# Output stage rebuilt on 64-by-64 array tiles with two PSUM buffers, whole-image stores, covariance issued once per piece, and a smaller sample for the centring shift

A Trainium2 kernel in raw Bass, reviewed for correctness before it was run.

## The reference

~~~python
import numpy as np
import jax
import jax.numpy as jnp
def _softmax(x, axis=-1):
    return jax.nn.softmax(x, axis=axis)
def _gelu(x):
    return jax.nn.gelu(x, approximate=True)
def _silu(x):
    return jax.nn.silu(x)
def _sigmoid(x):
    return jax.nn.sigmoid(x)
def _layernorm(x, axis=-1, eps=1e-05):
    m = jnp.mean(x, axis=axis, keepdims=True)
    v = jnp.var(x, axis=axis, keepdims=True)
    return (x - m) / jnp.sqrt(v + eps)
def _scatter_add(tgt, idx, src, axis=0):
    return tgt.at[idx].add(src)
def _segment_sum(src, seg, n):
    return jax.ops.segment_sum(src, seg, n)
kernel_name = 'mk_conv_seq_d1_conv_nchw512_r2_243efe'
def setup_inputs(seed: int=0):
    np.random.seed(seed)
    _w = jnp.asarray
    def _rec_inputs():
        import jax
        import jax.numpy as jnp
        _gk = jax.random.key(seed)
        x = -9.26e-05 + 0.9999 * jax.random.normal(jax.random.fold_in(_gk, 1), (32, 256, 48, 48), jnp.float32)
        return x
    x = _rec_inputs()
    def _L0_conv_setup():
        import jax, jax.numpy as jnp
        import numpy as np
        G = 32
        EPS = 1e-05
        N_ITER = 10
        def isqrt_newton_schulz(A, num_iters):
            B, dim, _ = A.shape
            normA = jnp.linalg.norm(A.reshape(B, -1), axis=1)[:, None, None]
            Y = A / normA
            I = jnp.eye(dim, dtype=A.dtype)[None]
            Z = jnp.broadcast_to(I, A.shape)
            for _ in range(num_iters):
                T = 0.5 * (3.0 * I - Z @ Y)
                Y = Y @ T
                Z = T @ Z
            return Z / jnp.sqrt(normA)
        key = jax.random.key(seed)
        kx, kw, kb = jax.random.split(key, 3)
        x = jax.random.normal(kx, (32, 256, 48, 48), dtype=jnp.float32)
        weight1 = jnp.eye(G, dtype=jnp.float32)[None] + 0.01 * jax.random.normal(kw, (1, G, G), dtype=jnp.float32)
        bias1 = 0.01 * jax.random.normal(kb, (1, G, 1), dtype=jnp.float32)
        return {'x': x, 'weight1': weight1, 'bias1': bias1}
    _L0_conv_all = _L0_conv_setup()
    _L0_conv_in = {k: v for k, v in _L0_conv_all.items() if k in ('weight1', 'bias1')}
    del _L0_conv_all
    return {'x': x, 'L0_conv_weight1': _L0_conv_in['weight1'], 'L0_conv_bias1': _L0_conv_in['bias1']}
def reference(x, L0_conv_weight1, L0_conv_bias1):
    import jax
    import jax.numpy as jnp
    def _L0_conv_ref(x, weight1, bias1):
        import jax, jax.numpy as jnp
        import numpy as np
        G = 32
        EPS = 1e-05
        N_ITER = 10
        def isqrt_newton_schulz(A, num_iters):
            B, dim, _ = A.shape
            normA = jnp.linalg.norm(A.reshape(B, -1), axis=1)[:, None, None]
            Y = A / normA
            I = jnp.eye(dim, dtype=A.dtype)[None]
            Z = jnp.broadcast_to(I, A.shape)
            for _ in range(num_iters):
                T = 0.5 * (3.0 * I - Z @ Y)
                Y = Y @ T
                Z = T @ Z
            return Z / jnp.sqrt(normA)
        N, C, H, W = x.shape
        x1 = x.reshape(N, C // G, G, H, W).transpose(0, 2, 1, 3, 4).reshape(N, G, -1)
        mean = x1.mean(-1, keepdims=True)
        xc = x1 - mean
        M = xc.shape[2]
        cov = xc @ xc.transpose(0, 2, 1) / M + EPS * jnp.eye(G, dtype=x.dtype)
        decorr = isqrt_newton_schulz(cov, N_ITER)
        y = weight1 @ decorr @ xc + bias1
        return y.reshape(N, G, C // G, H, W).transpose(0, 2, 1, 3, 4).reshape(N, C, H, W)
    def _gn(v, G=32, eps=1e-05):
        B_, C_, H_, W_ = v.shape
        g = v.reshape(B_, G, C_ // G, H_, W_)
        m = jnp.mean(g, axis=(2, 3, 4), keepdims=True)
        s = jnp.var(g, axis=(2, 3, 4), keepdims=True)
        return ((g - m) / jnp.sqrt(s + eps)).reshape(v.shape)
    def _ln_c(v, eps=1e-06):
        m = jnp.mean(v, axis=1, keepdims=True)
        s = jnp.var(v, axis=1, keepdims=True)
        return (v - m) / jnp.sqrt(s + eps)
    def _ln_t(v, eps=1e-05):
        m = jnp.mean(v, axis=-1, keepdims=True)
        s = jnp.var(v, axis=-1, keepdims=True)
        return (v - m) / jnp.sqrt(s + eps)
    def _to_tokens(v):
        B_, C_, H_, W_ = v.shape
        return v.reshape(B_, C_, H_ * W_).transpose(0, 2, 1)
    def _from_tokens(t, like):
        B_, C_, H_, W_ = like.shape
        return t.transpose(0, 2, 1).reshape(B_, C_, H_, W_)
    x = _L0_conv_ref(x, L0_conv_weight1, L0_conv_bias1)
    return x
_drawn_inputs = setup_inputs
def setup_inputs(seed=0):
    import zlib
    import numpy as np
    out = dict(_drawn_inputs(seed))
    spreads = {}
    factors = {'L0_conv_bias1': 5.583}
    for name, (base, spread) in spreads.items():
        noise = np.random.default_rng([zlib.crc32(name.encode()), seed]).standard_normal(out[name].shape)
        drawn = base * np.exp(spread * noise) if base else spread * noise
        out[name] = jnp.asarray(drawn.astype(out[name].dtype))
    for name, factor in factors.items():
        out[name] = (out[name] * factor).astype(out[name].dtype)
    return out
~~~

## The kernel before

This version passed the check below.

~~~python
from contextlib import ExitStack
import concourse.bass as bass
from concourse import mybir
FP32 = mybir.dt.float32
FP32R = mybir.dt.float32r
ALU = mybir.AluOpType
ACT = mybir.ActivationFunctionType
AX = mybir.AxisListType
IMAGES, CHANNELS, PIXELS = 32, 256, 48 * 48
G = 32
P = 128
BLOCKS = P // G
HALVES = CHANNELS // P
SAMPLES = CHANNELS // G * PIXELS
EPS = 1e-5
NEWTON = 10
PAIR = 2
PAIRS = IMAGES // PAIR
SLOTS = 8
PERIOD = SLOTS // PAIR
Q = PAIR * G
SHIFT_PIXELS = PIXELS // 2
PIECES = 3
PIECE = PIXELS // PIECES
IMAGE_PIECES = HALVES * PIECES
TILES = PIECE // G
TILE = G + 4
SHIFT_AT = 1
CENTRE_PARTS = 2
CENTRES = HALVES * CENTRE_PARTS
FILL = 2
BANK = 512
STRIPS = 4
SECTION = PIXELS // STRIPS
STRIP = SECTION // PIECES
GATHER, NORM, NEXT_0 = 0, 1, 2
FOLD = NEXT_0 + 1 + 2 * (NEWTON - 1)
SPREAD = FOLD + 1
STEPS = SPREAD + 1
ASIDE = NEXT_0 + 8
EXTRA = [int(ASIDE <= t < ASIDE + 4) for t in range(STEPS)]
DVE_OPS = [m + e for m, e in zip([4, 5] + [1] * (STEPS - 3) + [2], EXTRA)]
DVE_TOTAL = sum(DVE_OPS)
PLACES = [1, 2] + list(range(4, STEPS + 2))
FLAT = PAIR * IMAGE_PIECES
STEP_AT = {place: t for t, place in enumerate(PLACES)}
assert PLACES[-1] == 2 * FLAT
def works(*places):
    return [[(w[0], *map(int, w[1:].split("."))) for w in place.split()] for place in places]
BULK = works("", "T1.0", "T1.1", "", "T1.2", "T1.3 T1.4",
             "T1.5", "T1.6", "T1.7", "T1.8", "T1.9 E0", "T1.10",
             "T1.11 T2.0", "T2.1", "T2.2", "T2.3", "T2.4", "T2.5",
             "T2.6", "T2.7", "T2.8", "T2.9", "E1", "T2.10 T2.11")
CENTRE_AT = (1, 2, 3, 4)
FILL_SCALAR = {(0, 0): [(2, "sum")], (0, 1): [(2, (0, 1))], (0, 2): [(2, (2, 3))], (0, 3): [(3, "sum")],
               (1, 0): [(3, (0,))], (1, 1): [(3, (1,))], (1, 2): [(3, (2,))], (1, 3): [(3, (3,))],
               (1, 4): [(4, "sum")], (1, 5): [(4, (0, 1))], (1, 6): [(4, (2,))], (1, 7): [(4, (3,)), (5, "sum")],
               (1, 10): [(5, (0, 1))], (1, 11): [(5, (2, 3))]}
FILL_SHIFT = {(0, 2): 1, (0, 7): 2, (1, 0): 3, (1, 5): 4, (1, 10): 5}
C_COV, C_REST, C_OUTER, C_NORM = 0, G, G + 4, 2 * G + 4
C_PRODUCT, C_NEXT, C_SPREAD, C_OFFSET = 0, G, 2 * Q, 0
def dve_after(step):
    return sum(DVE_OPS[:step + 1])
def dve_needed(step):
    return dve_after(step - 1) - EXTRA[step - 1]
def whiten(nc, x, weight, bias, out):
    x_v = x.rearrange("n (h p) a b -> n p h (a b)", h=HALVES)
    out_v = out.rearrange("n (h b p) (j a) w -> n h j p b (a w)", h=HALVES, b=STRIPS, j=STRIPS)
    ctx = ExitStack()
    with ctx:
        def sb(name, shape, dt=FP32):
            return ctx.enter_context(nc.sbuf_tensor(name, shape, dt))
        def pb(name, shape):
            return ctx.enter_context(nc.psum_tensor(name, shape, FP32))
        def sem(name):
            return ctx.enter_context(nc.semaphore(name))
        xs = [sb(f"image{i}", [P, HALVES, PIXELS]) for i in range(SLOTS)]
        xt = [sb(f"transposed{i}", [P, TILES, TILE]) for i in range(IMAGE_PIECES)]
        junk = sb("junk", [P, SHIFT_PIXELS], mybir.dt.bfloat16)
        eye = sb("eye", [P, P])
        eye_col = sb("eye_col", [P, G])
        mean_col = sb("mean_col", [P, G])
        shift_mat = sb("shift_mat", [P, P])
        blocks = sb("blocks", [P, BLOCKS, G])
        pick = sb("pick", [Q, PAIR, BLOCKS, G])
        eps_eye = sb("eps_eye", [Q, G])
        eye15 = sb("eye15", [Q, G])
        w_nat = sb("w_nat", [P, G])
        w_t = sb("w_t", [P, G])
        b_col = sb("b_col", [P, 1])
        shift_sum = sb("shift_sum", [P, 2])
        shift = sb("shift", [P, 2])
        stats = sb("stats", [P, 2, PAIR, G + 1])
        d_col = sb("d_col", [Q, 1])
        d_mask = sb("d_mask", [Q, PAIR])
        outer = sb("outer", [Q, G])
        cov = sb("cov", [Q, G])
        cov_sq = sb("cov_sq", [Q, G])
        col_all = sb("col", [P, 11])
        col = col_all[0:Q, :]
        yz = sb("yz", [Q, 2, G])
        t_mat = sb("t_mat", [Q, G])
        folded = sb("folded", [Q, BLOCKS, G])
        apply_w = sb("apply_w", [P, 2, PAIR, G])
        y_bias = sb("y_bias", [P, 2, PAIR])
        credits = sb("credits", [P, 24])
        ROW, ROOT, RECIP, TWICE, HALF_RN, HALF_ROOT, RECIP2, QUOTIENT, RSQ = (col[:, i:i + 1] for i in range(9))
        cov_ps = pb("cov_ps", [P, 2, BANK])
        y_ps = pb("y_ps", [P, STRIPS, BANK])
        chain_ps = pb("chain_ps", [P, BANK])
        shift_ps = pb("shift_ps", [P, BANK])
        consts_in = sem("consts_in")
        first_in = sem("first_in")
        loaded = [[sem(f"loaded{i}_{h}") for h in range(HALVES)] for i in range(SLOTS)]
        stored = [[sem(f"stored{i}_{h}") for h in range(HALVES)] for i in range(SLOTS)]
        eye_ready = sem("eye_ready")
        setup_pool = sem("setup_pool")
        setup_dve = sem("setup_dve")
        shift_mat_ready = sem("shift_mat_ready")
        consts_ready = sem("consts_ready")
        summed = sem("summed")
        shift_ready = sem("shift_ready")
        shift_copied = sem("shift_copied")
        centred = sem("centred")
        transposed = sem("transposed")
        cov_done = sem("cov_done")
        cov_read = sem("cov_read")
        chain_pe = sem("chain_pe")
        chain_dve = sem("chain_dve")
        chain_act = sem("chain_act")
        y_done = sem("y_done")
        y_read = sem("y_read")
        block = ctx.enter_context(nc.Block())
        def exists(r, c):
            return not isinstance(r, int) or 0 <= c < PAIRS
        def image(r, c, i):
            return PAIR * PERIOD * r + PAIR * c + i
        def slot_of(c, i):
            return PAIR * (c % PERIOD) + i
        def later(c, i, d):
            return c + (i + d) // PAIR, (i + d) % PAIR
        def filling(r, c):
            return isinstance(r, int) and c < FILL
        def places(r, c):
            for f in range(FLAT):
                for m in range(2):
                    if f == 0 and m == 0:
                        t, pair = STEP_AT[2 * FLAT], c - 2
                    else:
                        t, pair = STEP_AT.get(2 * f + m), c - 1
                    yield f, m, t if exists(r, pair) else None, pair
        def output_at(c, f):
            pair, flat = (c - 2, f - 1) if f else (c - 3, FLAT - 1)
            return pair, flat // IMAGE_PIECES, flat % IMAGE_PIECES
        def phases(eng, phase):
            for c in range(PAIRS + 3):
                phase(0, c)
        @block.sync
        def _(sp):
            for n in range(SLOTS):
                for h in range(HALVES):
                    a = 0
                    if n == h == 0:
                        a = SHIFT_PIXELS
                        sp.dma_start(xs[n][:, h, 0:a], x_v[n, :, h, 0:a]).then_inc(first_in, 16)
                    sp.dma_start(xs[n][:, h, a:], x_v[n, :, h, a:]).then_inc(loaded[n][h], 16)
                if n == PAIR - 1:
                    for b in range(BLOCKS):
                        sp.dma_start(w_nat[G * b:G * (b + 1), :], weight[0]).then_inc(consts_in, 16)
                        sp.dma_start(b_col[G * b:G * (b + 1), :], bias[0]).then_inc(consts_in, 16)
            def store(n, h, q, strip):
                sp.wait_ge(y_read, IMAGE_PIECES * n + PIECES * h + q + 1 + 2)
                slot = xs[n % SLOTS][:, h, :].rearrange("p (b s) -> p b s", b=STRIPS)
                for j in range(STRIPS):
                    rows = slice(P // STRIPS * j, P // STRIPS * (j + 1))
                    sp.dma_start(out_v[n, h, j, :, :, strip], slot[rows, :, strip]).then_inc(stored[n % SLOTS][h], 16)
            def load_next(n, h):
                sp.wait_ge(stored[n % SLOTS][h], 16 * STRIPS * (n // SLOTS) + 16 * STRIPS)
                sp.dma_start(xs[n % SLOTS][:, h, :], x_v[n + SLOTS, :, h, :]).then_inc(loaded[n % SLOTS][h], 16)
            for n in range(IMAGES):
                for h in range(HALVES):
                    if n == IMAGES - 1:
                        for q in range(PIECES):
                            store(n, h, q, slice(STRIP * q, STRIP * (q + 1)))
                    else:
                        store(n, h, PIECES - 1, slice(0, SECTION))
                    before = HALVES * n + h - 1
                    if 0 <= before and before // HALVES + SLOTS < IMAGES:
                        load_next(before // HALVES, before % HALVES)
            for n in range(SLOTS):
                for h in range(HALVES):
                    stores = IMAGES // SLOTS + (PIECES - 1 if n == SLOTS - 1 else 0)
                    sp.wait_ge(stored[n][h], 16 * STRIPS * stores)
        @block.gpsimd
        def _(pool):
            nc.gpsimd.memset(eye[:], 0.0).then_inc(setup_pool, 1)
            pool.wait_ge(setup_pool, 1)
            nc.gpsimd.affine_select(out=eye[:], in_=eye[:], compare_op=ALU.not_equal, fill=1.0, base=0,
                                    pattern=[[-1, P]], channel_multiplier=1).then_inc(eye_ready, 1)
        @block.scalar
        def _(act):
            def sum_shift(r, c, i):
                n = image(r, c, i)
                if isinstance(n, int) and n == 0:
                    act.wait_ge(first_in, 16)
                else:
                    act.wait_ge(loaded[slot_of(c, i)][0], 16 * (r + c // PERIOD) + 16)
                nc.scalar.activation(junk[:], xs[slot_of(c, i)][:, 0, 0:SHIFT_PIXELS], ACT.Identity,
                                     accum_out=shift_sum[:, i:i + 1]).then_inc(summed, 1)
            def centre(r, c, i, k):
                n = image(r, c, i)
                h, o = k // CENTRE_PARTS, k % CENTRE_PARTS * (PIXELS // CENTRE_PARTS)
                if k == 0:
                    act.wait_ge(shift_ready, n + 1)
                    nc.scalar.copy(shift[:, i:i + 1], shift_ps[:, 0:1]).then_inc(shift_copied, 1)
                    act.wait_ge(shift_copied, n + 1 + 1)
                part = xs[slot_of(c, i)][:, h, o:o + PIXELS // CENTRE_PARTS]
                if not (isinstance(n, int) and n == k == 0):
                    act.wait_ge(loaded[slot_of(c, i)][h], 16 * (r + c // PERIOD) + 16)
                nc.scalar.activation(part, part, ACT.Identity, bias=shift[:, i:i + 1]).then_inc(centred, 1)
            def output(r, c, i, q):
                m = IMAGE_PIECES * image(r, c, i) + q
                if i == 0 and q == 0:
                    act.wait_ge(chain_dve, DVE_TOTAL * (PERIOD * r + c) + DVE_TOTAL)
                act.wait_ge(y_done, m + 1)
                slot = xs[slot_of(c, i)][:, q // PIECES, :].rearrange("p (b s) -> p b s", b=STRIPS)
                strip = slice(STRIP * (q % PIECES), STRIP * (q % PIECES + 1))
                nc.scalar.activation(slot[:, :, strip], y_ps[:, :, 0:STRIP], ACT.Identity,
                                     bias=y_bias[:, c % 2, i:i + 1]).then_inc(y_read, 1)
            def root(r, c, half):
                s = PERIOD * r + c
                if half:
                    act.wait_ge(chain_dve, DVE_TOTAL * s + dve_after(NORM))
                    nc.scalar.activation(HALF_ROOT, HALF_RN, ACT.Sqrt, scale=0.5).then_inc(chain_act, 1)
                else:
                    act.wait_ge(chain_pe, STEPS * s + NORM + 1)
                    nc.scalar.activation(ROOT, chain_ps[0:Q, C_NORM:C_NORM + 1], ACT.Sqrt).then_inc(chain_act, 1)
            def phase(r, c):
                for f in range(FLAT):
                    i, q = f // IMAGE_PIECES, f % IMAGE_PIECES
                    if f in (1, 2) and exists(r, c - 1):
                        root(r, c - 1, f == 2)
                    done = output_at(c, f)
                    if exists(r, done[0]):
                        output(r, *done)
                    ahead = later(c, i, 2)
                    if filling(r, c):
                        for n, what in FILL_SCALAR.get((c, f), []):
                            if what == "sum":
                                sum_shift(0, n // PAIR, n % PAIR)
                            else:
                                for k in what:
                                    centre(0, n // PAIR, n % PAIR, k)
                    elif exists(r, ahead[0]):
                        if q == 0:
                            sum_shift(r, *ahead)
                        for k, at in enumerate(CENTRE_AT):
                            if q == at:
                                centre(r, *ahead, k)
            for i in range(PAIR):
                sum_shift(0, 0, i)
                for k in range(CENTRES):
                    centre(0, 0, i, k)
            phases(act, phase)
        @block.vector
        def _(dve):
            done = [0]
            def then(ins):
                done[0] += 1
                ins.then_inc(setup_dve, 1)
                dve.wait_ge(setup_dve, done[0])
            dve.wait_ge(eye_ready, 1)
            for b in range(BLOCKS):
                rows = slice(G * b, G * (b + 1))
                then(nc.vector.tensor_copy(eye_col[rows, :], eye[rows, rows]))
            for b in range(BLOCKS):
                then(nc.vector.tensor_scalar(shift_mat[:, G * b:G * (b + 1)], eye_col[:],
                                             -1.0 / (BLOCKS * SHIFT_PIXELS), None, ALU.mult))
            ahead = [shift_copied, shift_mat_ready] + [cov_read, y_read] * 2 + [cov_done] * IMAGE_PIECES
            for i, free in enumerate(ahead):
                nc.vector.memset(credits[:, i:i + 1], 0.0).then_inc(free, 1)
            for padded in (col_all, blocks):
                then(nc.vector.memset(padded[:], 0.0))
            for b in range(BLOCKS):
                then(nc.vector.memset(blocks[G * b:G * (b + 1), b, :], 1.0))
            for tiles in xt:
                then(nc.vector.memset(tiles[:, :, G:G + 1], 1.0))
            def transpose(r, c, i, k):
                q, part = k // 2, k % 2
                h, o = q // PIECES, q % PIECES
                a = PIECE // 2 * part
                of_half = PIECE * o + a
                if of_half % (PIXELS // CENTRE_PARTS) == 0:
                    dve.wait_ge(centred, CENTRES * image(r, c, i) + CENTRE_PARTS * h + of_half // (PIXELS // CENTRE_PARTS) + 1)
                if part == 0:
                    dve.wait_ge(cov_done, IMAGE_PIECES * image(r, c, i) + q + 1)
                dst = xt[q][:, TILES // 2 * part:TILES // 2 * (part + 1), 0:G]
                nc.vector.transpose(dst, xs[slot_of(c, i)][:, h, of_half:of_half + PIECE // 2]).then_inc(transposed, 1)
            def covariance_out(r, c, i):
                n = image(r, c, i)
                dve.wait_ge(cov_done, IMAGE_PIECES * (n + 1) + IMAGE_PIECES)
                nc.vector.tensor_copy(stats[:, c % 2, i, :], cov_ps[:, i, 0:G + 1]).then_inc(cov_read, 1)
            def chain(r, c, t):
                s = PERIOD * r + c
                at = [dve_after(t - 1) if t else 0]
                dve.wait_ge(chain_pe, STEPS * s + t + 1)
                def link(ins):
                    at[0] += 1
                    ins.then_inc(chain_dve, 1)
                    dve.wait_ge(chain_dve, DVE_TOTAL * s + at[0])
                product = chain_ps[0:Q, C_PRODUCT:C_PRODUCT + G]
                following = chain_ps[0:Q, C_NEXT:C_NEXT + 2 * G].rearrange("p (m g) -> p m g", m=2)
                if t == GATHER:
                    link(nc.vector.tensor_copy(d_col[:], chain_ps[0:Q, C_REST:C_REST + 1]))
                    link(nc.vector.scalar_tensor_tensor(out=outer[:], in0=chain_ps[0:Q, C_OUTER:C_OUTER + G],
                                                        scalar=d_col[:, 0:1], in1=eps_eye[:],
                                                        op0=ALU.mult, op1=ALU.subtract))
                    link(nc.vector.scalar_tensor_tensor(out=cov[:], in0=chain_ps[0:Q, C_COV:C_COV + G], scalar=1.0,
                                                        in1=outer[:], op0=ALU.mult, op1=ALU.subtract))
                    link(nc.vector.scalar_tensor_tensor(out=cov_sq[:], in0=cov[:], scalar=1.0, in1=cov[:],
                                                        op0=ALU.mult, op1=ALU.mult, accum_out=ROW))
                elif t == NORM:
                    dve.wait_ge(chain_act, 2 * s + 1)
                    link(nc.vector.reciprocal(RECIP, ROOT))
                    link(nc.vector.scalar_tensor_tensor(out=TWICE, in0=chain_ps[0:Q, C_NORM:C_NORM + 1], scalar=RECIP,
                                                        in1=ROOT, op0=ALU.mult, op1=ALU.add))
                    link(nc.vector.reciprocal(HALF_RN, TWICE))
                    link(nc.vector.tensor_scalar(yz[:, 0, :], cov[:], HALF_RN, 2.0, ALU.mult, ALU.mult))
                    link(nc.vector.scalar_tensor_tensor(
                        out=yz[:, 1, :], in0=yz[:, 0, :], scalar=-0.5, in1=eye15[:], op0=ALU.mult, op1=ALU.add))
                elif t == NEXT_0:
                    link(nc.vector.tensor_copy(yz[:, 0, :], following[:, 0, :]))
                elif t < FOLD and (t - NEXT_0) % 2 == 1:
                    link(nc.vector.scalar_tensor_tensor(out=t_mat[:], in0=product, scalar=-0.5, in1=eye15[:],
                                                        op0=ALU.mult, op1=ALU.add))
                elif t < FOLD:
                    first = 1 if t == FOLD - 1 else 0
                    link(nc.vector.tensor_copy(yz[:, first:2], following[:, first:2]))
                elif t == FOLD:
                    link(nc.vector.tensor_scalar(
                        folded[:], chain_ps[0:Q, C_PRODUCT:C_PRODUCT + G].unsqueeze(1).to_broadcast([Q, BLOCKS, G]),
                        RSQ, None, ALU.mult))
                else:
                    if exists(r, c - 2):
                        dve.wait_ge(y_read, IMAGE_PIECES * image(r, c - 1, 0) + 2)
                    spread = chain_ps[:, C_SPREAD:C_SPREAD + PAIR * G].rearrange("p (i g) -> p i g", i=PAIR)
                    link(nc.vector.tensor_copy(apply_w[:, c % 2], spread))
                    link(nc.vector.tensor_scalar(y_bias[:, c % 2, :], chain_ps[:, C_OFFSET:C_OFFSET + PAIR], -1.0,
                                                 b_col[:, 0:1], ALU.mult, ALU.add))
                if t == ASIDE:
                    link(nc.vector.tensor_scalar(d_mask[:], blocks[0:Q, 0:PAIR, 0], d_col[:, 0:1], None, ALU.mult))
                elif t == ASIDE + 1:
                    dve.wait_ge(chain_act, 2 * s + 2)
                    link(nc.vector.reciprocal(RECIP2, HALF_ROOT))
                elif t == ASIDE + 2:
                    link(nc.vector.tensor_scalar(QUOTIENT, RECIP2, HALF_RN, 0.5, ALU.mult, ALU.mult))
                elif t == ASIDE + 3:
                    link(nc.vector.tensor_tensor(RSQ, QUOTIENT, HALF_ROOT, ALU.add))
            def phase(r, c):
                for f, m, t, pair in places(r, c):
                    if t is not None:
                        chain(r, pair, t)
                    for kind, n, *what in BULK[2 * f + m]:
                        target = later(c, 0, n)
                        if not exists(r, target[0]):
                            continue
                        if kind == "E":
                            covariance_out(r, *target)
                        else:
                            transpose(r, *target, *what)
            for k in range(2 * IMAGE_PIECES):
                transpose(0, 0, 0, k)
            then(nc.vector.tensor_scalar(mean_col[:], eye_col[:], 1.0 / SAMPLES, None, ALU.mult))
            then(nc.vector.tensor_scalar(eps_eye[:], eye_col[0:Q, :], EPS, None, ALU.mult))
            for b in range(BLOCKS):
                for i in range(PAIR):
                    then(nc.vector.tensor_copy(pick[:, i, b, :], eye[0:Q, G * i:G * (i + 1)]))
            then(nc.vector.tensor_scalar(eye15[:], eye_col[0:Q, :], 1.5, None, ALU.mult))
            dve.wait_ge(consts_in, 16 * 2 * BLOCKS)
            then(nc.vector.transpose(w_t[:], w_nat[:]))
            nc.vector.memset(credits[:, len(ahead):len(ahead) + 1], 0.0).then_inc(consts_ready, 1)
            phases(dve, phase)
        @block.tensor
        def _(pe):
            def shift_of(r, c, i):
                n = image(r, c, i)
                pe.wait_ge(summed, n + 1)
                pe.wait_ge(shift_copied, n + 1)
                nc.tensor.matmul(shift_ps[:, 0:1], shift_mat[:], shift_sum[:, i:i + 1],
                                 start=True, stop=True).then_inc(shift_ready, 1)
            def chain(r, c, t):
                s = PERIOD * r + c
                if t == GATHER:
                    pe.wait_ge(cov_read, PAIR * s + PAIR + 2)
                    if exists(r, c - 1):
                        pe.wait_ge(chain_dve, DVE_TOTAL * s)
                    for i in range(PAIR):
                        rows = slice(G * i, G * (i + 1))
                        sums = stats[:, c % 2, i, :]
                        nc.tensor.matmul(chain_ps[rows, C_COV:C_COV + G + 1], mean_col[:], sums, start=True, stop=True)
                        ins = nc.tensor.matmul(chain_ps[rows, C_OUTER:C_OUTER + G], sums[:, G:G + 1].to_broadcast([P, G]),
                                               mean_col[:], start=True, stop=True)
                    ins.then_inc(chain_pe, 1)
                    return
                pe.wait_ge(chain_dve, DVE_TOTAL * s + dve_needed(t))
                if t == NORM:
                    ins = nc.tensor.matmul(chain_ps[0:Q, C_NORM:C_NORM + 1], blocks[:, 0:PAIR, :].rearrange("p b g -> p (b g)"),
                                           col_all[:, 0:1], start=True, stop=True)
                elif t <= FOLD:
                    for i in range(PAIR):
                        rows = slice(G * i, G * (i + 1))
                        y, z, factor = yz[rows, 0, :], yz[rows, 1, :], t_mat[rows, :]
                        if t == NEXT_0:
                            ins = nc.tensor.matmul(chain_ps[rows, C_NEXT:C_NEXT + G], y, z, start=True, stop=True)
                        elif t == FOLD:
                            ins = nc.tensor.matmul(chain_ps[rows, C_PRODUCT:C_PRODUCT + G], z, w_t[rows, :], start=True, stop=True)
                        elif (t - NEXT_0) % 2 == 1:
                            ins = nc.tensor.matmul(chain_ps[rows, C_PRODUCT:C_PRODUCT + G], z, y, start=True, stop=True)
                        elif t == FOLD - 1:
                            ins = nc.tensor.matmul(chain_ps[rows, C_NEXT + G:C_NEXT + 2 * G], factor, z, start=True, stop=True)
                        else:
                            ins = nc.tensor.matmul(chain_ps[rows, C_NEXT:C_NEXT + 2 * G], factor,
                                                   yz[rows].rearrange("p m g -> p (m g)"), start=True, stop=True)
                else:
                    for i in range(PAIR):
                        at = C_SPREAD + G * i
                        nc.tensor.matmul(chain_ps[:, at:at + G], pick[:, i, :, :].rearrange("p b g -> p (b g)"),
                                         folded[:, 0, :], start=True, stop=True)
                    ins = nc.tensor.matmul(chain_ps[:, C_OFFSET:C_OFFSET + PAIR],
                                           folded[:].rearrange("p b g -> p (b g)"), d_mask[:],
                                           start=True, stop=True)
                ins.then_inc(chain_pe, 1)
            def covariance(r, c, i, q, part):
                n = image(r, c, i)
                if q == 0 and part == 0:
                    pe.wait_ge(cov_read, n + 1)
                pe.wait_ge(transposed, 2 * (IMAGE_PIECES * n + q) + 1 + part)
                for t in range(TILES // 2 * part, TILES // 2 * (part + 1)):
                    rows = slice(G * (t % BLOCKS), G * (t % BLOCKS + 1))
                    ins = nc.tensor.matmul(cov_ps[rows, i, 0:G + 1], xt[q][:, t, 0:G], xt[q][:, t, 0:G + 1],
                                           start=q == 0 and t < BLOCKS, stop=q == IMAGE_PIECES - 1 and t >= TILES - BLOCKS)
                if part == 1:
                    ins.then_inc(cov_done, 1)
            def output(r, c, i, q):
                if i == 0 and q == 0:
                    pe.wait_ge(chain_dve, DVE_TOTAL * (PERIOD * r + c) + DVE_TOTAL)
                pe.wait_ge(y_read, IMAGE_PIECES * image(r, c, i) + q + 2)
                h = q // PIECES
                for j in range(STRIPS):
                    a = SECTION * j + STRIP * (q % PIECES)
                    for b in range(STRIPS):
                        rows = slice(G * b, G * (b + 1))
                        ins = nc.tensor.matmul(y_ps[G * j:G * (j + 1), b, 0:STRIP], apply_w[rows, c % 2, i, :],
                                               xs[slot_of(c, i)][rows, h, a:a + STRIP], start=True, stop=True)
                ins.then_inc(y_done, 1)
            def phase(r, c):
                for f, m, t, pair in places(r, c):
                    i, q = f // IMAGE_PIECES, f % IMAGE_PIECES
                    if exists(r, c):
                        covariance(r, c, i, q, m)
                    if m == 0 and filling(r, c) and (c, f) in FILL_SHIFT:
                        shift_of(0, FILL_SHIFT[c, f] // PAIR, FILL_SHIFT[c, f] % PAIR)
                    done = output_at(c, f)
                    if m == 1 and exists(r, done[0]):
                        output(r, *done)
                    if (c, f, m) == (1, 0, 0):
                        pe.wait_ge(consts_ready, 1)
                    if t is not None:
                        chain(r, pair, t)
                    ahead = later(c, i, 2)
                    if m == 1 and q == SHIFT_AT and exists(r, ahead[0]) and not filling(r, c):
                        shift_of(r, *ahead)
            pe.wait_ge(shift_mat_ready, 1)
            shift_of(0, 0, 0)
            phases(pe, phase)
def kernel(x, L0_conv_weight1, L0_conv_bias1):
    import numpy as np
    import concourse.bacc as bacc
    from concourse.bass_utils import run_bass_kernel_spmd
    nc = bacc.Bacc("TRN2", target_bir_lowering=False, num_devices=1)
    arrays = {"x": np.ascontiguousarray(x), "weight1": np.ascontiguousarray(L0_conv_weight1),
              "bias1": np.ascontiguousarray(L0_conv_bias1)}
    ins = [nc.dram_tensor(name, a.shape, mybir.dt.from_np(a.dtype), kind="ExternalInput").ap()
           for name, a in arrays.items()]
    out = nc.dram_tensor("y", arrays["x"].shape, FP32, kind="ExternalOutput").ap()
    whiten(nc, *ins, out)
    return run_bass_kernel_spmd(nc, [arrays], core_ids=[0]).results[0]["y"]
~~~

## The change

The output matmuls move from 32-row tiles to 64-row tiles. Their weight is made block-diagonal by multiplying the spread matrix by a `parity` mask, so four matmuls cover one 384-pixel strip of both channel halves. `y_ps` becomes two alternating buffers, so PE can work one strip ahead of ScalarE, and the stores become large row-contiguous transfers that undo the swap of partition halves. Covariance matmuls are issued once per piece. The rough centring shift is estimated from an eighth of the first half's pixels, which shortens the ScalarE sum and the first load.

~~~diff
--- before.py
+++ after.py
@@ -18,9 +18,9 @@
 PAIRS = IMAGES // PAIR
 SLOTS = 8
 PERIOD = SLOTS // PAIR
 Q = PAIR * G
-SHIFT_PIXELS = PIXELS // 2
+SHIFT_PIXELS = PIXELS // 8
 PIECES = 3
 PIECE = PIXELS // PIECES
 IMAGE_PIECES = HALVES * PIECES
 TILES = PIECE // G
@@ -29,11 +29,8 @@
 CENTRE_PARTS = 2
 CENTRES = HALVES * CENTRE_PARTS
 FILL = 2
 BANK = 512
-STRIPS = 4
-SECTION = PIXELS // STRIPS
-STRIP = SECTION // PIECES
 GATHER, NORM, NEXT_0 = 0, 1, 2
 FOLD = NEXT_0 + 1 + 2 * (NEWTON - 1)
 SPREAD = FOLD + 1
 STEPS = SPREAD + 1
@@ -42,8 +39,10 @@
 DVE_OPS = [m + e for m, e in zip([4, 5] + [1] * (STEPS - 3) + [2], EXTRA)]
 DVE_TOTAL = sum(DVE_OPS)
 PLACES = [1, 2] + list(range(4, STEPS + 2))
 FLAT = PAIR * IMAGE_PIECES
+HALF = P // 2
+STRIP = PIXELS // IMAGE_PIECES
 STEP_AT = {place: t for t, place in enumerate(PLACES)}
 assert PLACES[-1] == 2 * FLAT
 def works(*places):
     return [[(w[0], *map(int, w[1:].split("."))) for w in place.split()] for place in places]
@@ -64,9 +63,9 @@
 def dve_needed(step):
     return dve_after(step - 1) - EXTRA[step - 1]
 def whiten(nc, x, weight, bias, out):
     x_v = x.rearrange("n (h p) a b -> n p h (a b)", h=HALVES)
-    out_v = out.rearrange("n (h b p) (j a) w -> n h j p b (a w)", h=HALVES, b=STRIPS, j=STRIPS)
+    out_v = out.rearrange("n (h p) a b -> n p h (a b)", h=HALVES)
     ctx = ExitStack()
     with ctx:
         def sb(name, shape, dt=FP32):
             return ctx.enter_context(nc.sbuf_tensor(name, shape, dt))
@@ -100,14 +99,15 @@
         col = col_all[0:Q, :]
         yz = sb("yz", [Q, 2, G])
         t_mat = sb("t_mat", [Q, G])
         folded = sb("folded", [Q, BLOCKS, G])
-        apply_w = sb("apply_w", [P, 2, PAIR, G])
+        apply_w = sb("apply_w", [P, 2, PAIR, 2, G])
+        parity = sb("parity", [P, 2, G])
         y_bias = sb("y_bias", [P, 2, PAIR])
         credits = sb("credits", [P, 24])
         ROW, ROOT, RECIP, TWICE, HALF_RN, HALF_ROOT, RECIP2, QUOTIENT, RSQ = (col[:, i:i + 1] for i in range(9))
         cov_ps = pb("cov_ps", [P, 2, BANK])
-        y_ps = pb("y_ps", [P, STRIPS, BANK])
+        y_ps = pb("y_ps", [P, 2, HALVES, BANK])
         chain_ps = pb("chain_ps", [P, BANK])
         shift_ps = pb("shift_ps", [P, BANK])
         consts_in = sem("consts_in")
         first_in = sem("first_in")
@@ -167,31 +167,31 @@
                 if n == PAIR - 1:
                     for b in range(BLOCKS):
                         sp.dma_start(w_nat[G * b:G * (b + 1), :], weight[0]).then_inc(consts_in, 16)
                         sp.dma_start(b_col[G * b:G * (b + 1), :], bias[0]).then_inc(consts_in, 16)
-            def store(n, h, q, strip):
-                sp.wait_ge(y_read, IMAGE_PIECES * n + PIECES * h + q + 1 + 2)
-                slot = xs[n % SLOTS][:, h, :].rearrange("p (b s) -> p b s", b=STRIPS)
-                for j in range(STRIPS):
-                    rows = slice(P // STRIPS * j, P // STRIPS * (j + 1))
-                    sp.dma_start(out_v[n, h, j, :, :, strip], slot[rows, :, strip]).then_inc(stored[n % SLOTS][h], 16)
-            def load_next(n, h):
-                sp.wait_ge(stored[n % SLOTS][h], 16 * STRIPS * (n // SLOTS) + 16 * STRIPS)
-                sp.dma_start(xs[n % SLOTS][:, h, :], x_v[n + SLOTS, :, h, :]).then_inc(loaded[n % SLOTS][h], 16)
+            def store(n, pieces):
+                sp.wait_ge(y_read, IMAGE_PIECES * n + pieces.stop + 2)
+                cols = slice(STRIP * pieces.start, STRIP * pieces.stop)
+                slot = xs[n % SLOTS]
+                sp.dma_start(out_v[n, :, 0, cols], slot[:, 0, cols]).then_inc(stored[n % SLOTS][0], 16)
+                for rows, channels in ((slice(0, HALF), slice(HALF, P)), (slice(HALF, P), slice(0, HALF))):
+                    sp.dma_start(out_v[n, channels, 1, cols], slot[rows, 1, cols]).then_inc(stored[n % SLOTS][1], 16)
+            def load_next(n):
+                for h in range(HALVES):
+                    sp.wait_ge(stored[n % SLOTS][h], 16 * (1 + h) * (n // SLOTS + 1))
+                    sp.dma_start(xs[n % SLOTS][:, h, :], x_v[n + SLOTS, :, h, :]).then_inc(loaded[n % SLOTS][h], 16)
             for n in range(IMAGES):
-                for h in range(HALVES):
-                    if n == IMAGES - 1:
-                        for q in range(PIECES):
-                            store(n, h, q, slice(STRIP * q, STRIP * (q + 1)))
-                    else:
-                        store(n, h, PIECES - 1, slice(0, SECTION))
-                    before = HALVES * n + h - 1
-                    if 0 <= before and before // HALVES + SLOTS < IMAGES:
-                        load_next(before // HALVES, before % HALVES)
+                if n == IMAGES - 1:
+                    for q in range(0, IMAGE_PIECES, 2):
+                        store(n, slice(q, q + 2))
+                else:
+                    store(n, slice(0, IMAGE_PIECES))
+                if 0 < n <= IMAGES - SLOTS:
+                    load_next(n - 1)
             for n in range(SLOTS):
                 for h in range(HALVES):
-                    stores = IMAGES // SLOTS + (PIECES - 1 if n == SLOTS - 1 else 0)
-                    sp.wait_ge(stored[n][h], 16 * STRIPS * stores)
+                    stores = IMAGES // SLOTS + (IMAGE_PIECES // 2 - 1 if n == SLOTS - 1 else 0)
+                    sp.wait_ge(stored[n][h], 16 * (1 + h) * stores)
         @block.gpsimd
         def _(pool):
             nc.gpsimd.memset(eye[:], 0.0).then_inc(setup_pool, 1)
             pool.wait_ge(setup_pool, 1)
@@ -222,12 +222,10 @@
                 m = IMAGE_PIECES * image(r, c, i) + q
                 if i == 0 and q == 0:
                     act.wait_ge(chain_dve, DVE_TOTAL * (PERIOD * r + c) + DVE_TOTAL)
                 act.wait_ge(y_done, m + 1)
-                slot = xs[slot_of(c, i)][:, q // PIECES, :].rearrange("p (b s) -> p b s", b=STRIPS)
-                strip = slice(STRIP * (q % PIECES), STRIP * (q % PIECES + 1))
-                nc.scalar.activation(slot[:, :, strip], y_ps[:, :, 0:STRIP], ACT.Identity,
-                                     bias=y_bias[:, c % 2, i:i + 1]).then_inc(y_read, 1)
+                nc.scalar.activation(xs[slot_of(c, i)][:, :, STRIP * q:STRIP * (q + 1)], y_ps[:, q % 2, :, 0:STRIP],
+                                     ACT.Identity, bias=y_bias[:, c % 2, i:i + 1]).then_inc(y_read, 1)
             def root(r, c, half):
                 s = PERIOD * r + c
                 if half:
                     act.wait_ge(chain_dve, DVE_TOTAL * s + dve_after(NORM))
@@ -343,9 +341,10 @@
                 else:
                     if exists(r, c - 2):
                         dve.wait_ge(y_read, IMAGE_PIECES * image(r, c - 1, 0) + 2)
                     spread = chain_ps[:, C_SPREAD:C_SPREAD + PAIR * G].rearrange("p (i g) -> p i g", i=PAIR)
-                    link(nc.vector.tensor_copy(apply_w[:, c % 2], spread))
+                    link(nc.vector.tensor_tensor(apply_w[:, c % 2], spread.unsqueeze(2).to_broadcast([P, PAIR, 2, G]),
+                                                 parity[:].unsqueeze(1).to_broadcast([P, PAIR, 2, G]), ALU.mult))
                     link(nc.vector.tensor_scalar(y_bias[:, c % 2, :], chain_ps[:, C_OFFSET:C_OFFSET + PAIR], -1.0,
                                                  b_col[:, 0:1], ALU.mult, ALU.add))
                 if t == ASIDE:
                     link(nc.vector.tensor_scalar(d_mask[:], blocks[0:Q, 0:PAIR, 0], d_col[:, 0:1], None, ALU.mult))
@@ -369,8 +368,9 @@
                         else:
                             transpose(r, *target, *what)
             for k in range(2 * IMAGE_PIECES):
                 transpose(0, 0, 0, k)
+            then(nc.vector.tensor_tensor(parity[:], blocks[:, 0:2, :], blocks[:, 2:4, :], ALU.add))
             then(nc.vector.tensor_scalar(mean_col[:], eye_col[:], 1.0 / SAMPLES, None, ALU.mult))
             then(nc.vector.tensor_scalar(eps_eye[:], eye_col[0:Q, :], EPS, None, ALU.mult))
             for b in range(BLOCKS):
                 for i in range(PAIR):
@@ -429,36 +429,34 @@
                     ins = nc.tensor.matmul(chain_ps[:, C_OFFSET:C_OFFSET + PAIR],
                                            folded[:].rearrange("p b g -> p (b g)"), d_mask[:],
                                            start=True, stop=True)
                 ins.then_inc(chain_pe, 1)
-            def covariance(r, c, i, q, part):
+            def covariance(r, c, i, q):
                 n = image(r, c, i)
-                if q == 0 and part == 0:
+                if q == 0:
                     pe.wait_ge(cov_read, n + 1)
-                pe.wait_ge(transposed, 2 * (IMAGE_PIECES * n + q) + 1 + part)
-                for t in range(TILES // 2 * part, TILES // 2 * (part + 1)):
+                pe.wait_ge(transposed, 2 * (IMAGE_PIECES * n + q) + 2)
+                for t in range(TILES):
                     rows = slice(G * (t % BLOCKS), G * (t % BLOCKS + 1))
                     ins = nc.tensor.matmul(cov_ps[rows, i, 0:G + 1], xt[q][:, t, 0:G], xt[q][:, t, 0:G + 1],
                                            start=q == 0 and t < BLOCKS, stop=q == IMAGE_PIECES - 1 and t >= TILES - BLOCKS)
-                if part == 1:
-                    ins.then_inc(cov_done, 1)
+                ins.then_inc(cov_done, 1)
             def output(r, c, i, q):
                 if i == 0 and q == 0:
                     pe.wait_ge(chain_dve, DVE_TOTAL * (PERIOD * r + c) + DVE_TOTAL)
-                pe.wait_ge(y_read, IMAGE_PIECES * image(r, c, i) + q + 2)
-                h = q // PIECES
-                for j in range(STRIPS):
-                    a = SECTION * j + STRIP * (q % PIECES)
-                    for b in range(STRIPS):
-                        rows = slice(G * b, G * (b + 1))
-                        ins = nc.tensor.matmul(y_ps[G * j:G * (j + 1), b, 0:STRIP], apply_w[rows, c % 2, i, :],
-                                               xs[slot_of(c, i)][rows, h, a:a + STRIP], start=True, stop=True)
+                pe.wait_ge(y_read, IMAGE_PIECES * image(r, c, i) + q + 1)
+                for row in range(2):
+                    for col in range(2):
+                        rows, out_rows = slice(HALF * row, HALF * (row + 1)), slice(HALF * col, HALF * (col + 1))
+                        h = row ^ col
+                        ins = nc.tensor.matmul(y_ps[out_rows, q % 2, h, 0:STRIP], apply_w[rows, c % 2, i].rearrange("p k g -> p (k g)"),
+                                               xs[slot_of(c, i)][rows, h, STRIP * q:STRIP * (q + 1)], start=True, stop=True)
                 ins.then_inc(y_done, 1)
             def phase(r, c):
                 for f, m, t, pair in places(r, c):
                     i, q = f // IMAGE_PIECES, f % IMAGE_PIECES
-                    if exists(r, c):
-                        covariance(r, c, i, q, m)
+                    if m == 0 and exists(r, c):
+                        covariance(r, c, i, q)
                     if m == 0 and filling(r, c) and (c, f) in FILL_SHIFT:
                         shift_of(0, FILL_SHIFT[c, f] // PAIR, FILL_SHIFT[c, f] % PAIR)
                     done = output_at(c, f)
                     if m == 1 and exists(r, done[0]):
~~~

## The check

The check is the build for the chip, then a run in the instruction-level simulator with its race detector on. The run must end, and the outputs must be finite and agree with the reference within bounds. The ways it can end:

A. it passes
B. a data race: two accesses to the same memory (SBUF, PSUM or DRAM) that nothing orders, a PSUM bank conflict among them
C. a semaphore race: a wait that different increments can meet, or an increment or clear that is not ordered with a wait and can change what the wait sees
D. deadlock or hang: instructions wait on each other for ever, whether the build finds the cycle, the simulator stops, or the run times out
E. NaN or inf turns up in an output or on the way
F. wrong values: finite, but they differ from the reference by more than the check allows
G. a read of memory that was never written or still holds another tile's data, or an access out of bounds
H. the build refuses the kernel: no space, an operand or instruction that the hardware rules do not allow, or a check of the builder such as low-precision accumulation
I. the chip stops the program with an error

## The review, before the run

**`y_ps`.** `[P, 2, HALVES, BANK]` is still four banks; with two for `cov_ps` and one each for `chain_ps` and `shift_ps` the total is eight. With `h = row ^ col`, bank (q%2, 0) gets row 0 on partitions 0-63 and row 1 on 64-127, and bank (q%2, 1) the reverse. No two row tiles therefore share a bank and quadrant.

Two credits make `y_read` equal 2 plus the strips read. PE's wait for m+1 means strip m-2 has been read. Six strips per image keeps q%2 equal to m%2. Safe.

**Weights and layout.** `parity[p,k,:]` is 1 where the block number mod 2 is k, so 64 rows of `apply_w` form a block-diagonal 64x64. For h=1 the output halves are swapped, and the two `store` DMAs swap them back. The bias depends only on p mod 32, so the swap leaves it right. `apply_w` and `y_bias` reuse keeps the wait on `y_read` for pair c-2.

**In-place output.** ScalarE overwrites 384 columns after `y_done` m+1. PE's next strip reads other columns. Safe.

**Store counts.** Each image adds 16 to `stored[..][0]` and 32 to `stored[..][1]`, matching `16 * (1 + h) * (n // SLOTS + 1)`. Slot 7 ends with 3+3=6 rounds, which is 4+2. `load_next` runs for images 0 to 23. Image 8 is loaded only after image 1's last strip, and ScalarE issues that strip before `sum_shift` of image 8, so this is a stall and not a cycle.

**Covariance.** PE now needs both transposes at m=0. For image (c,1), piece q is needed at place 12+2q. T1.1, T1.3, T1.5, T1.7, T1.9 and T1.11 come at places 2, 5, 6, 7, 9 and 12. Image (c,0) was transposed in the previous phase, or before the phases for image 0. `cov_done` comes no later in PE's order than before. No cycle found.

**`SHIFT_PIXELS`: the place that deserves least trust.** It goes from 1152 to 288. The `shift_mat` factor and the `junk` width follow it, and a rougher shift is harmless because `d_col` corrects the mean.

The same constant also splits image 0's first load: `a = SHIFT_PIXELS`. The first DMA, on `first_in`, now fills columns 0:288. The second, on `loaded[0][0]`, fills 288:2304.

`centre` did not change. Its part is `PIXELS // CENTRE_PARTS`, which is 1152 columns. Its load wait is skipped for the first part of image 0: `if not (isinstance(n, int) and n == k == 0)`. That exemption was valid when `first_in` covered exactly 0:1152. Now the activation reads and rewrites 288:1152, which belong to the second DMA.

Other possible orderings of that pair were checked:
- `sum_shift(0,0,0)` waits only on `first_in`.
- `shift_of` on PE waits on `shift_mat_ready`, `summed` and `shift_copied`.
- `shift_ready` and `shift_copied` come from PE, ScalarE and a DVE credit.
- None of these has observed `loaded[0][0]`; ScalarE first waits on it at k=1, after the activation.
- Both DMAs being on SP's queue gives no order. The Trainium skill's DMA page says a completion semaphore is what shows that data has landed.

By estimate the second DMA is about 1 MB, roughly 3 µs of transfer. The sum, one matmul and the copy may take less, so the overlap is also likely in time. On a chip, late columns would miss the shift or be centred from stale bytes. The unordered pair of DMA write and ScalarE read/write exists whatever the timing.

**Build rules.** The new `tensor_tensor` has three free dims and one PSUM input. SBUF use changes by under 2 KiB per partition. Safe.

Chances: A 3%, B 77%, C 2%, D 2%, E 5%, F 2%, G 7%, H 2%, I 0%.
Forecast: B

## The result

The version failed with a data race.

~~~text
RaceCondition: Single-core race (core 0)
READ(image0) without proper synchronization with prior op WRITE(image0) that updates loaded0_0 to 16, but this READ only waited on loaded0_0 >= 0. The prior op is SDMA packets on HWDGE queue of SP (qSPDynamicHW) engines 0,1,2,3,4,5,6,7,8,9,10,11,12,13,14,15 (#1 on engine 0).
Prior Instruction I-53 :  SP DMACopy out=[dt.float32@image0_set+288:[[4608, 128], [1, 2016]]] in=[dt.float32@x_set+288:[[2304, 128], [1, 2016]]] queue=qSPDynamicHW mode=Copy oob_is_err=True cce_op=AluOpType.bypass single_packet=False ant_dge_precooked=True  update:S[loaded0_0]+=16
Current Instruction I-339 : ACT Activation wait:S[shift_copied]>=2 out=[dt.float32@image0_set:[[4608, 128], [1, 1152]]] in=[dt.float32@image0_set:[[4608, 128], [1, 1152]], dt.float32@shift_set:[[2, 128], [1, 1]], 1, 0] func=ActivationFunctionType.Identity  update:S[centred]++1
~~~

## The repair

A later version passed the same check. Against the failing version:

~~~diff
--- before.py
+++ after.py
@@ -161,7 +161,7 @@
                 for h in range(HALVES):
                     a = 0
                     if n == h == 0:
-                        a = SHIFT_PIXELS
+                        a = PIXELS // CENTRE_PARTS
                         sp.dma_start(xs[n][:, h, 0:a], x_v[n, :, h, 0:a]).then_inc(first_in, 16)
                     sp.dma_start(xs[n][:, h, a:], x_v[n, :, h, a:]).then_inc(loaded[n][h], 16)
                 if n == PAIR - 1:
~~~

## Why

**The fault.** One constant served two purposes, and a wait depended on its old value. The change sets `SHIFT_PIXELS = PIXELS // 8`, which is 288 instead of 1152.

`SHIFT_PIXELS` sets how many pixels `sum_shift` adds up. It also set where image 0's first half is cut into two loads, through `a = SHIFT_PIXELS`. After the change, the DMA that increments `first_in` writes columns 0 to 287. The DMA that increments `loaded[0][0]` writes columns 288 to 2303.

`centre` works on parts of `PIXELS // CENTRE_PARTS`, which is still 1152 columns. It skips the load wait for one part: `if not (isinstance(n, int) and n == k == 0)`. That exemption is correct only if `first_in` covers the whole part. In the earlier version both numbers were 1152, so it did. Now columns 288 to 1151, 864 per partition, are read and rewritten with no wait on the DMA that fills them.

**What ScalarE has observed at that point.**
- `sum_shift(0, 0, 0)` waits for `first_in` at 16 and increments `summed`.
- PE waits for `summed` at 1, and for the DVE credits on `shift_mat_ready` and `shift_copied`. It then increments `shift_ready`.
- ScalarE waits for `shift_ready` at 1 and copies the shift. That copy takes `shift_copied` from the credit's 1 to 2.
- ScalarE waits for `shift_copied` at 2 and starts the centring activation.

Nothing in this chain depends on `loaded[0][0]`. ScalarE first waits on that semaphore for k = 1, after the activation in question.

**The tool's message.** The prior instruction writes `image0_set+288` with `[1, 2016]`, and 288 + 2016 = 2304. The current instruction is the activation with `wait:S[shift_copied]>=2`, which reads and writes `[1, 1152]` from column 0 and increments `centred`. This is `centre(0, 0, 0, 0)`. The detector says it had waited only on `loaded0_0 >= 0`, which means not at all.

**The repair.** Its single line, `a = PIXELS // CENTRE_PARTS`, ties the split to the width of the part that is exempt from the wait. The first DMA covers columns 0 to 1151 again. ScalarE has already waited for `first_in` before `centre`, so the read is ordered. The second DMA writes 1152 to 2303, and the k = 1 part waits on `loaded[0][0]`. `sum_shift` still reads only columns 0 to 287, which lie inside the first DMA.

This cures the fault, because the two accesses no longer overlap without a wait between them. Its price is that the first load is again 1152 columns.

**What had nothing to do with it.** The 64-row output matmuls, `parity`, the double-buffered `y_ps`, the new stores and the covariance issued once per piece stay as they were in the version that passed. So does the smaller sample, with its `junk` width and `shift_mat` factor.

**Not settled.** The message reports a missing order. It does not say whether the second DMA's bytes had landed when the activation ran. No output values from the failing version are shown. Keeping `a = SHIFT_PIXELS` and dropping the exemption, so that the first part also waits on `loaded[0][0]`, should also order the pair (not run).

## On a chip

It could do harm on a chip. The Trainium skill's page "DMA: Bandwidth & Descriptors" says a DMA's data is known to have landed only at the full semaphore count and that sharing a queue gives no order, so columns 288 to 1151 of image 0 could be centred from old bytes or left without the shift. Whether the timing would make this happen is not shown by any run.

## The review in hindsight

The forecast was right, and it named the exact pair of accesses. The deciding step was following `SHIFT_PIXELS` beyond the sum to its other use: "The same constant also splits image 0's first load: `a = SHIFT_PIXELS`." The review then went to the unchanged `centre` and tested its exemption: "That exemption was valid when `first_in` covered exactly 0:1152." It also closed the escape routes by listing what ScalarE had observed, and it ruled out order from SP's queue. It rightly separated the missing order from the estimate of timing.

One side check contains a slip. The review puts T1.7 and T1.9 at places 7 and 9. In `BULK`, counted from 0, they stand at places 8 and 10. The pieces that need them are used at places 18 and 20, so the conclusion that no cycle arises still holds.

## What to carry to other kernels

When a constant changes, list every use of it, and look for unchanged code that relied on its equality with another constant. A skipped wait is a claim that an earlier wait covers every byte the instruction touches, so recompute both ranges whenever either width can move. Define the split of a load by the widest range that any consumer touches without the later wait, and do not count on two DMAs of one queue finishing in order.
